# A change to a kernel

A Trainium2 kernel in raw Bass. Each change is traced through the code before it is run; then its result is given, and at the end why.

## The kernel

This version passes the check below. Parts that the changes do not touch are left out, as marked.

~~~python
from contextlib import ExitStack
import numpy as np
import concourse.bass as bass
from concourse import mybir
F32 = mybir.dt.float32
BF16 = mybir.dt.bfloat16
I32 = mybir.dt.int32
ALU = mybir.AluOpType
ACT = mybir.ActivationFunctionType
AX = mybir.AxisListType
P = 128
S = 64
B = 64
H = 16
DH = 8
NT = B * S // P
T = 4
G = NT // T
GB = 2 * T
# ... lines 20 to 31 left out
def columns(widths):
    at, where = 0, {}
# ... lines 34 to 37 left out
class Count:
    def __init__(self, i, per):
        self.i, self.per = i, per
    def __call__(self, n):
        assert 1 <= n <= self.per
        return self.i * self.per + n
class Chain:
    def __init__(self, eng, sem, i, per):
        self.eng, self.sem, self.at, self.n = eng, sem, Count(i, per), 0
    def __call__(self, ins):
        self.n += 1
        ins.then_inc(self.sem, 1)
        self.eng.wait_ge(self.sem, self.at(self.n))
class Norm:
    def __init__(self, sb):
        self.sums, self.stats, self.moments = sb("sums", [P, T, P]), sb("stats", [P, T, 6]), sb("mom", [P, T, 2])
def residual_step(nc, c, norm, step, tile, t, branch, x):
    step(nc.vector.tensor_tensor(norm.sums[:, t, :], branch, x, ALU.add))
    step(nc.vector.bn_stats(norm.stats[:, t, :], norm.sums[:, t, :]))
    nc.vector.tensor_scalar(c["stream"][:, bass.ds(tile, 1), :], norm.sums[:, t, :], 1.0, None, ALU.mult)
    return nc.vector.bn_aggr(norm.moments[:, t, :], norm.stats[:, t, :])
def keep_moments(nc, c, norm, i):
    return nc.vector.tensor_scalar(c["moments"][:, bass.ds(i * T, T), :], norm.moments[:, :, :], 1.0, None, ALU.mult)
def attention_phase(nc, ctx, c, name, cross):
    sb = lambda n, shape, dt=F32: ctx.enter_context(nc.sbuf_tensor(f"{name}_{n}", shape, dt))
# ... lines 63 to 65 left out
    stream, moments, rstd, ps = c["stream"], c["moments"], c["rstd"], c["psum"]
    pre = "c_" if cross else "a_"
    scale = float(DH) ** -0.5
    xs = sb("xs", [P, T, P])
# ... lines 70 to 74 left out
    prob = sb("prob", [P, 2, H, S])
    probT = sb("probT", [P, 2, PAIRS, P])
    top = sb("top", [P, 2, H])
# ... lines 78 to 80 left out
    norm = Norm(sb)
# ... lines 82 to 89 left out
        s["ctx_in"] = sem("ctx_in")
        s["cT_sb"] = sem("cT_sb")
        s["cT_ps"] = sem("cT_ps")
    STEPS = (4 if cross else 5) * T
    with nc.Block() as block:
# ... lines 95 to 102 left out
        def _(pe):
            pe.wait_ge(s["v_ones"], 1)
            with pe.Fori(0, G) as i:
# ... lines 106 to 108 left out
                    last = nc.tensor.transpose(ps[:, 0, t * P:(t + 1) * P], xs[:, t, :], k("ident"))
# ... lines 110 to 113 left out
                        last = nc.tensor.transpose(ps[:, 1, t * P:(t + 1) * P], cs[:, t, :], k("ident"))
# ... lines 115 to 132 left out
                def scores(t):
# ... lines 134 to 145 left out
                    pe.wait_ge(s["exped"], per_tile(t + 1))
# ... lines 147 to 166 left out
                        pe.wait_ge(s["tile_done"], per_tile(t))
                    nc.tensor.transpose(ps[:, 7, 0:P], ao[:, t % 2, :], k("ident")).then_inc(s["aoT_ps"], 1)
# ... lines 169 to 208 left out
        def _(dve):
# ... lines 210 to 214 left out
            with dve.Fori(0, G) as i:
                one, per_tile = Count(i, 1), Count(i, T)
                step = Chain(dve, s["steps"], i, STEPS)
# ... lines 218 to 243 left out
                    dve.wait_ge(s["scores"], per_tile(t + 1))
# ... lines 245 to 248 left out
                        step(nc.vector.tensor_tensor(prob[:, t % 2, :, :], sc, c["relbias"][:, :, :], ALU.add))
# ... lines 250 to 253 left out
                def divide(t):
                    dve.wait_ge(s["pv_ps"], per_tile(t + 1))
                    pv = ps[:, 6, 0:PAIRS * VW].rearrange("p (j v) -> p j v", v=VW)
                    step(nc.vector.reciprocal(inv[:, t % 2, :].rearrange("p (j e) -> p j e", e=2), pv[:, :, 2 * DH:VW]))
                    nc.vector.tensor_tensor(
                        ao[:, t % 2, :].rearrange("p (j e d) -> p j e d", e=2, d=DH),
                        pv[:, :, 0:2 * DH].rearrange("p j (e d) -> p j e d", e=2),
                        inv[:, t % 2, :].rearrange("p (j e) -> p j e", e=2).unsqueeze(3).to_broadcast([P, PAIRS, 2, DH]),
                        ALU.mult).then_inc(s["ao_ready"], 1)
# ... lines 263 to 266 left out
                    residual_step(nc, c, norm, step, i * T + t, t, ps[:, 7, P:2 * P], xs[:, t, :]).then_inc(s["tile_done"], 1)
# ... lines 268 to 276 left out
                dve.wait_ge(s["tile_done"], per_tile(T))
# ... lines 278 to 281 left out
        def _(pool):
            with pool.Fori(0, G) as i:
# ... lines 284 to 288 left out
                else:
                    pool.wait_ge(s["xT_ps"], one(1))
                    nc.gpsimd.tensor_tensor(xs[:, :, :], xs[:, :, :], w("a_bo").unsqueeze(1).to_broadcast([P, T, P]),
                                            ALU.add).then_inc(s["bo_added"], 1)
                pool.wait_ge(s["proj_sb"], one(1))
                for t in range(T):
                    if t >= 2:
                        pool.wait_ge(s["scores"], per_tile(t - 1))
# ... lines 297 to 301 left out
                pool.wait_ge(s["turn_done"], one(1))
# ... lines 303 to 305 left out
        last = nc.vector.tensor_scalar(xs[:, t, :], c["stream"][:, bass.ds(tile, 1), :], c["moments"][:, bass.ds(tile, 1), 0],
                                       c["rstd"][:, bass.ds(tile, 1)], ALU.subtract, ALU.mult)
    return last
def experts_phase(nc, ctx, c, name):
    sb = lambda n, shape, dt=F32: ctx.enter_context(nc.sbuf_tensor(f"{name}_{n}", shape, dt))
# ... lines 311 to 313 left out
    w, ps = c["w"], c["psum"]
    E, F = 8, 64
    C = E * F // P
    xs, xT, norm = sb("xs", [P, T, P]), sb("xT", [P, T * P]), Norm(sb)
    logits, best, gap = sb("logits", [P, T, E]), sb("best", [P, T, E]), sb("gap", [P, T])
    chosen, prob = sb("chosen", [P, T, E]), sb("prob", [P, T, E, F], BF16)
    relu, gated, hid = sb("relu", [P, 2, T * P]), sb("gated", [P, 2, T * P]), sb("hid", [P, C + 1, T * P])
    yT = sb("yT", [P, T * P])
    STEPS = 5 + 2 * T
    with nc.Block() as block:
        @block.tensor
        def _(pe):
            pe.wait_ge(s["pad_zero"], 1)
            with pe.Fori(0, G) as i:
                one, up, down = Count(i, 1), Count(i, C + 1), Count(i, C)
                pe.wait_ge(s["staged"], one(1))
                for t in range(T):
                    last = nc.tensor.transpose(ps[:, 0, t * P:(t + 1) * P], xs[:, t, :], c["const"]("ident"))
# ... lines 332 to 342 left out
                def pick(n):
                    if n == 0:
                        pe.wait_ge(s["prob"], one(1))
# ... lines 346 to 366 left out
                    last = nc.tensor.transpose(ps[:, 7, t * P:(t + 1) * P], yT[:, t * P:(t + 1) * P], c["const"]("ident"))
                last.then_inc(s["y_ps"], 1)
                pe.wait_ge(s["turn_done"], one(1))
        @block.scalar
        def _(act):
            with act.Fori(0, G) as i:
                one, up, down = Count(i, 1), Count(i, C + 1), Count(i, C)
                act.wait_ge(s["xT_ps"], one(1))
                nc.scalar.copy(xT[:, :], ps[:, 0, :]).then_inc(s["xT_sb"], 1)
                act.wait_ge(s["gap"], one(1))
                nc.scalar.activation(gap[:, :], gap[:, :], ACT.Exp).then_inc(s["expgap"], 1)
# ... lines 378 to 396 left out
                nc.scalar.copy(yT[:, :], ps[:, 6, :]).then_inc(s["down_sb"], 1)
                act.wait_ge(s["turn_done"], one(1))
        @block.vector
        def _(dve):
            nc.vector.memset(hid[:, C, :], 0.0).then_inc(s["pad_zero"], 1)
            with dve.Fori(0, G) as i:
                one, up, down = Count(i, 1), Count(i, C + 1), Count(i, C)
                step = Chain(dve, s["steps"], i, STEPS)
                stage_tiles(nc, c, xs, i).then_inc(s["staged"], 1)
# ... lines 406 to 416 left out
                nc.vector.tensor_tensor(prob[:, :, :, :], chosen[:, :, :].unsqueeze(3).to_broadcast([P, T, E, F]),
                                        gap[:, :].unsqueeze(2).unsqueeze(3).to_broadcast([P, T, E, F]), ALU.mult).then_inc(s["prob"], 1)
# ... lines 419 to 424 left out
                for t in range(T):
                    if t == 0:
                        dve.wait_ge(s["y_ps"], one(1))
                    residual_step(nc, c, norm, step, i * T + t, t, ps[:, 7, t * P:(t + 1) * P], xs[:, t, :]).then_inc(s["tile_done"], 1)
                dve.wait_ge(s["tile_done"], Count(i, T)(T))
                assert step.n == STEPS, step.n
                keep_moments(nc, c, norm, i).then_inc(s["turn_done"], 1)
                dve.wait_ge(s["turn_done"], one(1))
def fourier_phase(nc, ctx, c, name):
    sb = lambda n, shape, dt=F32: ctx.enter_context(nc.sbuf_tensor(f"{name}_{n}", shape, dt))
# ... lines 435 to 437 left out
    w, ps = c["w"], c["psum"]
# ... lines 439 to 442 left out
    UPG = T * KU + Q4 * 2
    MAGIC = 1.5 * 2.0 ** 23
    TWO_PI, HALF_PI = 6.2831850, 1.5707962
    xs, xT, norm = sb("xs", [P, T, P]), sb("xT", [P, T * P]), Norm(sb)
# ... lines 447 to 454 left out
    oT, yT = sb("oT", [P, Q4, T * P]), sb("yT", [P, T * P])
# ... lines 456 to 458 left out
    STEPS = UPG + 2 * T
    with nc.Block() as block:
        @block.tensor
        def _(pe):
            pe.wait_ge(s["consts"], 6)
            with pe.Fori(0, G) as i:
                one, per_tile, unit, quarter = Count(i, 1), Count(i, T), Count(i, UPG), Count(i, Q4)
                pe.wait_ge(s["staged"], one(1))
                for t in range(T):
                    last = nc.tensor.transpose(ps[:, 6, t * P:(t + 1) * P], xs[:, t, :], c["const"]("ident"))
# ... lines 469 to 514 left out
                            last = nc.tensor.transpose(ps[:, 6 + n // 4, (n % 4) * P:(n % 4 + 1) * P], kvs[:, q, e, :], c["const"]("ident"))
# ... lines 516 to 543 left out
                for par in range(2):
                    for q in range(Q4):
                        if par == 0:
                            pe.wait_ge(s["o_sb"], quarter(q + 1))
                        at = (par * Q4 + q) * P
# ... lines 549 to 551 left out
                last.then_inc(s["y_ps"], 1)
                pe.wait_ge(s["yT_sb"], one(1))
                for t in range(T):
                    last = nc.tensor.transpose(ps[:, 7, t * P:(t + 1) * P], yT[:, t * P:(t + 1) * P], c["const"]("ident"))
                last.then_inc(s["yt_ps"], 1)
                pe.wait_ge(s["turn_done"], one(1))
        @block.scalar
        def _(act):
# ... lines 560 to 563 left out
            with act.Fori(0, G) as i:
                one, per_tile, unit, quarter = Count(i, 1), Count(i, T), Count(i, UPG), Count(i, Q4)
                act.wait_ge(s["xT_ps"], one(1))
                nc.scalar.copy(xT[:, :], ps[:, 6, :]).then_inc(s["xT_sb"], 1)
                act.wait_ge(s["qkv_ps"], one(1))
                nc.scalar.activation(qT[:, :], ps[:, 4, :], ACT.Identity, bias=qb[:, :], scale=turn_scale)
                nc.scalar.activation(kT[:, :], ps[:, 5, :], ACT.Identity, bias=kb[:, :], scale=turn_scale).then_inc(s["qk_sb"], 1)
                def features(n):
# ... lines 572 to 588 left out
                    nc.scalar.activation(cos, view(wrap[:, n % 2, :]), ACT.Sin, bias=half_pi[:, :], scale=-TWO_PI).then_inc(s["feats"], 1)
                for n in range(UPG):
                    features(n)
                    v = n - T * KU
                    if n < T * KU:
                        if n % 2 == 0 and n >= 2:
# ... lines 595 to 598 left out
                            nc.scalar.copy(kvs[:, :, :, :], ps[:, 4:6, :].rearrange("p a (b e m) -> p (a b) e m", b=2, e=2)).then_inc(s["kv_sb"], 1)
                    elif v == 0:
                        act.wait_ge(s["kv_ps"], per_tile(T))
                        act.wait_ge(s["kvT_ps"], per_tile(T - 1))
                        nc.scalar.copy(kvs[:, :, :, :], ps[:, 4:6, :].rearrange("p a (b e m) -> p (a b) e m", b=2, e=2)).then_inc(s["kv_sb"], 1)
                act.wait_ge(s["y_ps"], one(1))
                nc.scalar.activation(yT[:, :].rearrange("p (t b s) -> p b t s", b=2, s=S),
                                     ps[:, 6, :].rearrange("p (b t s) -> p b t s", b=2, s=S), ACT.Identity,
                                     bias=w("f_bo")).then_inc(s["yT_sb"], 1)
                act.wait_ge(s["turn_done"], one(1))
        @block.vector
        def _(dve):
# ... lines 611 to 613 left out
            with dve.Fori(0, G) as i:
                one, per_tile, unit, quarter = Count(i, 1), Count(i, T), Count(i, UPG), Count(i, Q4)
                step = Chain(dve, s["steps"], i, STEPS)
                stage_tiles(nc, c, xs, i).then_inc(s["staged"], 1)
# ... lines 618 to 652 left out
                for t in range(T):
                    if t == 0:
                        dve.wait_ge(s["yt_ps"], one(1))
                    residual_step(nc, c, norm, step, i * T + t, t, ps[:, 7, t * P:(t + 1) * P], xs[:, t, :]).then_inc(s["tile_done"], 1)
                dve.wait_ge(s["tile_done"], per_tile(T))
                assert step.n == STEPS, step.n
                keep_moments(nc, c, norm, i).then_inc(s["turn_done"], 1)
                dve.wait_ge(s["turn_done"], one(1))
        @block.gpsimd
        def _(pool):
            nc.gpsimd.tensor_tensor(projX[:, :, :], w("f_proj").unsqueeze(1).to_broadcast([P, H, M]),
                                    c["const"]("headmask").unsqueeze(2).to_broadcast([P, H, M]), ALU.mult).then_inc(s["consts"], 1)
def latents_phase(nc, ctx, c, name):
# ... lines 666 to 674 stand in the diff
    keep, drop, bias = sb("keep", [P, NT]), sb("drop", [P, NT]), sb("bias", [P, B])
    A, N = sb("A", [P, H, P]), sb("N", [P, H, P])
    ident, ident16 = c["const"]("ident"), c["ident16"]
    ones16, ones32 = sb("ones16", [P, P], BF16), sb("ones32", [P, P])
    with ExitStack() as early:
        load = lambda n, shape, dt=F32: early.enter_context(nc.sbuf_tensor(f"{name}_{n}", shape, dt))
        mats = load("mats", [P, 4, PAIRS, P])
        cs = load("cs", [P, NT, P])
        mask = load("mask", [P, NT + B], mybir.dt.uint8)
        stats = load("stats2", [P, 4, 6])
        xn = load("xn", [P, 4, P])
        momt = load("momt", [P, 4, 2])
        with nc.Block() as block:
            @block.sync
            def _(sp):
                sp.dma_start(mats[:, :, :, :], c["l_mats"]).then_inc(s["mats_in"], 16)
                sp.dma_start(mask[:, :], c["mask"]).then_inc(s["mats_in"], 16)
                sp.dma_start(cs[:, :, :], c["ctx"]).then_inc(s["ctx_in"], 16)
            @block.tensor
            def _(pe):
                pe.wait_ge(s["mats_in"], 32)
                for h in range(H):
# ... lines 697 to 699 left out
                    r = slice(par * S, par * S + S)
                    at = (h % 8 // 2) * P
                    nc.tensor.matmul(ps[:, par, at:at + P], mats[r, 0, h // 2, :], mats[r, 1, h // 2, :], start=True, stop=True)
                    last = nc.tensor.matmul(ps[:, 2 + par, at:at + P], mats[r, 2, h // 2, :], mats[r, 3, h // 2, :], start=True, stop=True)
# ... lines 704 to 706 left out
            def _(act):
                for q in range(2):
                    act.wait_ge(s["ab_ps"], q + 1)
                    for par in range(2):
                        heads = slice(8 * q + par, 8 * q + 8, 2)
                        nc.scalar.activation(A[:, heads, :], ps[:, par, :].rearrange("p (h d) -> p h d", d=P), ACT.Copy,
                                             scale=0.125).then_inc(s["ab_sb"], 1)
                        nc.scalar.copy(N[:, heads, :], ps[:, 2 + par, :].rearrange("p (h d) -> p h d", d=P)).then_inc(s["ab_sb"], 1)
# ... lines 715 to 718 left out
            def _(dve):
                nc.vector.memset(ones16[:, :], 1.0)
                nc.vector.memset(ones32[:, :], 1.0)
                dve.wait_ge(s["mats_in"], 32)
                nc.vector.tensor_scalar(keep[:, :], mask[:, 0:NT], 1.0, None, ALU.mult)
                nc.vector.tensor_scalar(drop[:, :], mask[:, 0:NT], -1.0, 1.0, ALU.mult, ALU.add)
                nc.vector.tensor_scalar(bias[:, :], mask[:, NT:NT + B], 1e30, 1e30, ALU.mult, ALU.subtract)
                dve.wait_ge(s["ctx_in"], 16)
                with dve.Fori(0, NT // 2) as i:
                    step = Chain(dve, s["prep_steps"], i, 3)
                    for u in range(2):
                        tile = i * 2 + u
                        nc.vector.tensor_scalar(xn[:, u, :], c["stream"][:, bass.ds(tile, 1), :], c["moments"][:, bass.ds(tile, 1), 0],
                                                c["rstd"][:, bass.ds(tile, 1)], ALU.subtract, ALU.mult)
                    step(nc.vector.tensor_scalar(xn[:, 2:4, :], cs[:, bass.ds(i * 2, 2), :], 1.0, None, ALU.mult))
                    nc.vector.tensor_scalar(c["stream"][:, bass.ds(i * 2, 2), :], xn[:, 0:2, :], 1.0, None, ALU.mult)
                    for u in range(4):
                        last = nc.vector.bn_stats(stats[:, u, :], xn[:, u, :])
                    step(last)
                    dve.sem_inc(s["taken"], 1)
                    for u in range(4):
                        last = nc.vector.bn_aggr(momt[:, u, :], stats[:, u, :])
                    step(last)
                    nc.vector.tensor_scalar(mom2[:, bass.ds(i * 2, 2), :], momt[:, 0:2, :], 1.0, None, ALU.mult)
                    nc.vector.tensor_scalar(momc[:, bass.ds(i * 2, 2), :], momt[:, 2:4, :], 1.0, None, ALU.mult).then_inc(s["prep"], 1)
                dve.wait_ge(s["prep"], NT // 2)
                nc.vector.tensor_scalar(rstd2[:, :], mom2[:, :, 1], LN_EPS, None, ALU.add)
                nc.vector.tensor_scalar(rstdc[:, :], momc[:, :, 1], LN_EPS, None, ALU.add).then_inc(s["stats2"], 1)
# ... lines 747 to 764 stand in the diff
            sp.dma_start(craw[:, :, :], c["ctx"][:, 0:T, :]).then_inc(s["ctx_in"], 16)
            with sp.Fori(1, G) as i:
                sp.wait_ge(s["scaled"], i)
# ... lines 768 to 775 stand in the diff
                for t in range(T):
# ... lines 777 to 793 stand in the diff
                        last = nc.tensor.matmul(ps[:, j // 4, (j % 4) * P:(j % 4 + 1) * P], th16[:, b, 2 * j:2 * j + 2, :],
# ... lines 795 to 804 stand in the diff
                    pe.wait_ge(s["diag"], batch(b + 1))
# ... lines 806 to 929 stand in the diff
        "mags mag_ps quant ws_ready staged ss1 root1 x_ready x_ps x_sb h_ps r_sb h_sb g_sb ss2 root2 q_ready q_ps q_sb y_ps "
        "tile_done turn_done steps wsteps taken out1").split()}
    w, ps = c["w"], c["psum"]
    HID = 512
    HC = HID // P
    MAGIC = 1.5 * 2.0 ** 23
    EPS_NORM, EPS_Q = 1e-8, 1e-5
    xs, norm = sb("xs", [P, T, P]), Norm(sb)
    wq, wtmp = sb("wq", [P, 2, HID], BF16), sb("wtmp", [P, 2, HID])
    mags, wmean, wscale, ones = sb("mags", [P, 2]), sb("wmean", [P, 2]), sb("wscale", [P, 2]), sb("ones", [P, P])
    sq, ss1, ss2 = sb("sq", [P, T, HID]), sb("ss1", [P, T]), sb("ss2", [P, T])
    xn, amax, xscale, deq = sb("xn", [P, T, P]), sb("amax", [P, T]), sb("xscale", [P, T]), sb("deq", [P, T])
# ... lines 942 to 944 left out
    hi, hiT = sb("hi", [P, T, HID], BF16), sb("hiT", [P, 2, HID], BF16)
    eps = sb("eps", [P, 1])
    raw = [w("b_w1"), w("b_w2")]
    EARLY, STEPS = 4, 2 * (3 + 6) + 3 * T
    def quantise(link, values, out, scales, deqs, biggest, width, weight_mean):
        wide = lambda a: a.unsqueeze(2).to_broadcast([P, T, width])
        link(nc.vector.tensor_reduce(biggest[:, :], values, AX.X, ALU.max, apply_absolute_value=True))
        link(nc.vector.tensor_scalar(biggest[:, :], biggest[:, :], EPS_Q, None, ALU.max))
        link(nc.vector.reciprocal(scales[:, :], biggest[:, :]))
# ... lines 954 to 957 left out
        return nc.vector.tensor_scalar(out, values, MAGIC, MAGIC, ALU.add, ALU.subtract)
    with nc.Block() as block:
        def down(pe, per_tile, t):
# ... lines 961 to 964 left out
            if t == T - 1:
                last.then_inc(s["y_ps"], 1)
        @block.tensor
        def _(pe):
# ... lines 969 to 971 left out
            with pe.Fori(0, G) as i:
# ... lines 973 to 975 left out
                    last = nc.tensor.matmul(ps[:, 0, t * P:(t + 1) * P], xi[:, t, :], c["ident16"][:, :], start=True, stop=True)
# ... lines 977 to 986 left out
                        last = nc.tensor.matmul(ps[:, 5 + t % 2, n * P:(n + 1) * P], hi[:, t, n * P:(n + 1) * P], c["ident16"][:, :],
                                                start=True, stop=True)
# ... lines 989 to 992 left out
                pe.wait_ge(s["turn_done"], one(1))
        @block.scalar
        def _(act):
            with act.Fori(0, G) as i:
                one, per_tile = Count(i, 1), Count(i, T)
                act.wait_ge(s["staged"], one(1))
# ... lines 999 to 1002 left out
                nc.scalar.activation(ss1[:, :], ss1[:, :], ACT.Sqrt, bias=eps[:, :], scale=1.0 / P).then_inc(s["root1"], 1)
                act.wait_ge(s["x_ps"], one(1))
                nc.scalar.copy(xiT[:, :], ps[:, 0, :]).then_inc(s["x_sb"], 1)
# ... lines 1006 to 1017 left out
                nc.scalar.activation(ss2[:, :], ss2[:, :], ACT.Sqrt, bias=eps[:, :], scale=1.0 / HID).then_inc(s["root2"], 1)
                for t in range(T):
                    act.wait_ge(s["q_ps"], per_tile(t + 1))
                    nc.scalar.copy(hiT[:, t % 2, :], ps[:, 5 + t % 2, :]).then_inc(s["q_sb"], 1)
                act.wait_ge(s["turn_done"], one(1))
        @block.vector
        def _(dve):
            early = Chain(dve, s["wsteps"], 0, EARLY)
# ... lines 1026 to 1039 left out
            with dve.Fori(0, G) as i:
                one, per_tile = Count(i, 1), Count(i, T)
                step = Chain(dve, s["steps"], i, STEPS)
                wide = lambda a, n: a.unsqueeze(2).to_broadcast([P, T, n])
                stage_tiles(nc, c, xs, i).then_inc(s["staged"], 1)
# ... lines 1045 to 1048 left out
                quantise(step, xn[:, :, :], xi[:, :, :], xscale, deq, amax, P, wmean[:, 0:1]).then_inc(s["x_ready"], 1)
                for t in range(T):
                    dve.wait_ge(s["h_sb"], per_tile(t + 1))
                    nc.vector.tensor_scalar(hh[:, t, :], r[:, t, :], w("b_as"), w("b_ab"), ALU.mult, ALU.add).then_inc(s["g_sb"], 1)
# ... lines 1053 to 1056 left out
                quantise(step, hn[:, :, :], hi[:, :, :], hscale, deq2, amax2, HID, wmean[:, 1:2]).then_inc(s["q_ready"], 1)
                dve.wait_ge(s["y_ps"], one(1))
                for t in range(T):
                    step(nc.vector.tensor_scalar(xn[:, t, :], ps[:, 7, t * P:(t + 1) * P], deq2[:, t:t + 1], None, ALU.mult))
                    residual_step(nc, c, norm, step, i * T + t, t, xn[:, t, :], xs[:, t, :]).then_inc(s["tile_done"], 1)
                dve.wait_ge(s["tile_done"], per_tile(T))
                assert step.n == STEPS, step.n
                keep_moments(nc, c, norm, i).then_inc(s["turn_done"], 1)
                dve.wait_ge(s["turn_done"], one(1))
def norm_phase(nc, ctx, c, name):
# ... lines 1067 to 1069 left out
    with nc.Block() as block:
        @block.vector
        def _(dve):
            nc.vector.tensor_scalar(rstd[:, :], c["moments"][:, :, 1], LN_EPS, None, ALU.add).then_inc(var_ready, 1)
            dve.wait_ge(root_ready, 1)
            nc.vector.reciprocal(rstd[:, :], rstd[:, :])
# ... lines 1076 to 1079 left out
def output_phase(nc, ctx, c, out):
    normed = c["sem"]("normed")
    stored = c["sem"]("stored")
    y = ctx.enter_context(nc.sbuf_tensor("y_out", [P, NT, P], F32))
    out = out.rearrange("(n k) s d -> (k s) n d", k=2)
    with nc.Block() as block:
        @block.vector
        def _(dve):
            with dve.Fori(0, NT) as i:
                nc.vector.tensor_scalar(y[:, bass.ds(i, 1), :], c["stream"][:, bass.ds(i, 1), :], c["moments"][:, bass.ds(i, 1), 0],
                                        c["rstd"][:, bass.ds(i, 1)], ALU.subtract, ALU.mult).then_inc(normed, 1)
        @block.sync
        def _(sp):
            with sp.Fori(0, G) as i:
                sp.wait_ge(normed, i * T + T)
                sp.dma_start(out[:, bass.ds(i * T, T), :], y[:, bass.ds(i * T, T), :]).then_inc(stored, 16)
# ... lines 1096 to 1105 stand in the diff
            return taken[-1]
        def phase_end():
            nc.clear_and_free_semaphores(taken)
            nc.all_engine_barrier()
# ... lines 1110 to 1133 stand in the diff
            def _(dve):
                nc.vector.memset(c["moments"][:, :, :], 0.0)
                nc.vector.memset(c["rstd"][:, :], 1.0)
        phases = [lambda x: attention_phase(nc, x, c, "a", False), lambda x: attention_phase(nc, x, c, "c", True),
# ... lines 1138 to 1143 stand in the diff
                phase(own)
                norm_phase(nc, own, c, f"n{n}")
                phase_end()
        with ExitStack() as own:
            output_phase(nc, own, c, out)
def laid_out(inp):
    f = {k: np.asarray(v) for k, v in inp.items()}
    col = lambda v: np.reshape(v, (-1, 1))
    rows = lambda v: np.broadcast_to(np.reshape(v, (1, -1)), (P, np.size(v)))
    turned = lambda wt: wt.reshape(H, 2, DH // 2, P)[:, ::-1].reshape(P, P).T
    w = {
        "a_wq": f["L0_attn_Wq"].T, "a_wk": f["L0_attn_Wk"].T, "a_wv": f["L0_attn_Wv"].T, "a_wo": f["L0_attn_Wo"].T,
        "a_bq": col(f["L0_attn_bq"]), "a_bk": col(f["L0_attn_bk"]), "a_bv": rows(f["L0_attn_bv"]), "a_bo": rows(f["L0_attn_bo"]),
# ... lines 1157 to 1165 left out
    w["f_proj"] = np.tile(f["L1_attn_proj_mat"], (H, 1))
# ... lines 1167 to 1197 left out
def kernel(**inputs):
# ... lines 1199 to 1202 left out
    ins = {n: nc.dram_tensor(f"in_{n}", a.shape, mybir.dt.from_np(a.dtype), kind="ExternalInput").ap() for n, a in arrays.items()}
# ... lines 1204 to 1206 left out
~~~

## The check

Each version is built for the chip and then run in the instruction-level simulator with its race detector on. The run must end, and the outputs must be finite and agree with the reference within bounds. A version can fail by a data race, a semaphore race, a deadlock, NaN or inf, wrong values, a read of memory that it has not written, or a refusal by the build. The simulator fills memory that was never written with NaN and refuses most reads of bytes that still belong to an earlier tile.

## Change 1, to the kernel above

~~~diff
--- before.py
+++ after.py
@@ -666,9 +666,9 @@
     sb = lambda n, shape, dt=F32: ctx.enter_context(nc.sbuf_tensor(f"{name}_{n}", shape, dt))
     s = {n: c["sem"](f"{name}_{n}") for n in (
         "mats_in ab_ps ab_sb stats2 root2 ctx_in prep prep_steps consts staged scaled latT_ps latT_sb ctxT_ps XT_sb X_ps X_sb "
-        "th_ps th_sb th16 rough top diag scores exped px_ps px_sb recip y_ps yT_sb yt_ps steps tile_done turn_done pool_steps taken").split()}
+        "th_ps th_sb th16 rough top diag scores exped sums share px_ps px_sb recip y_ps yT_sb yt_ps steps tile_done turn_done pool_steps taken XT16").split()}
     w, ps = c["w"], c["psum"]
-    xs, norm = sb("xs", [P, T, P]), Norm(sb)
+    norm = Norm(sb)
     lat, cx = sb("lat", [P, T, P]), sb("cx", [P, T, P])
     mom2, momc = sb("mom2", [P, NT, 2]), sb("momc", [P, NT, 2])
     rstd2, rstdc = sb("rstd2", [P, NT]), sb("rstdc", [P, NT])
@@ -747,18 +747,20 @@
                 dve.wait_ge(s["root2"], 1)
                 nc.vector.reciprocal(rstd2[:, :], rstd2[:, :])
                 nc.vector.reciprocal(rstdc[:, :], rstdc[:, :])
-    bias_now = sb("bias_now", [P, GB])
+    bias_now = sb("bias_now", [P, 2, GB])
     craw = sb("craw", [P, T, P])
-    gx = sb("gx", [P, 4, T, P])
+    gx = sb("gx", [P, 2, T, P])
     XT, XT16 = sb("XT", [P, GB, 2, S]), sb("XT16", [P, GB, 2 * S], BF16)
     X = sb("X", [P, GB, P])
     th, th16 = sb("th", [P, GB, H, S]), sb("th16", [P, GB, H, S], BF16)
     top, diag = sb("top", [P, 2, PAIRS]), sb("diag", [P, PAIRS, P], BF16)
-    prob = sb("prob", [P, 2, 2, 512])
+    prob = sb("prob", [P, 4, 2, 512])
     recip = sb("recip", [P, 2, 512])
+    share = sb("share", [P, 2, 2, 2, 512])
     px = sb("px", [P, H, GB, S])
     yT = sb("yT", [P, T * P])
     STEPS = 2 * T
+    BP = GB // 2
     with nc.Block() as block:
         @block.sync
         def _(sp):
@@ -768,8 +770,8 @@
                 sp.dma_start(craw[:, :, :], c["ctx"][:, bass.ds(i * T, T), :]).then_inc(s["ctx_in"], 16)
         @block.tensor
         def _(pe):
-            with pe.Fori(0, G) as i:
-                one, batch, head = Count(i, 1), Count(i, GB), Count(i, H)
+            def heads(g):
+                one, head = Count(g, 1), Count(g, H)
                 pe.wait_ge(s["staged"], one(1))
                 for t in range(T):
                     nc.tensor.transpose(ps[:, 0, t * P:(t + 1) * P], lat[:, t, :], ident)
@@ -777,17 +779,21 @@
                     last = nc.tensor.transpose(ps[:, 1, t * P:(t + 1) * P], cx[:, t, :], ident)
                 last.then_inc(s["latT_ps"], 1)
                 pe.wait_ge(s["XT_sb"], one(1))
-                for b in range(GB):
-                    last = nc.tensor.transpose(ps[:, 2 + b // 4, (b % 4) * P:(b % 4 + 1) * P], XT[:, b, :, :], ident)
-                last.then_inc(s["X_ps"], 1)
                 for h in range(H):
                     if h >= 4:
                         pe.wait_ge(s["th_sb"], head(h - 3))
-                    nc.tensor.matmul(ps[:, 4 + h % 4, :], A[:, h, :], XT[:, :, 1, :], start=True, stop=True).then_inc(s["th_ps"], 1)
+                    nc.tensor.matmul(ps[:, h % 4, :], A[:, h, :], XT[:, :, 1, :], start=True, stop=True).then_inc(s["th_ps"], 1)
+            def keys_back(g):
+                for b in range(GB):
+                    last = nc.tensor.transpose(ps[:, 4 + b // 4, (b % 4) * P:(b % 4 + 1) * P], XT[:, b, :, :], ident)
+                last.then_inc(s["X_ps"], 1)
+            def main(g):
+                one, batch, head, pair = Count(g, 1), Count(g, GB), Count(g, H), Count(g, BP)
                 def rough(b):
                     if b == 0:
-                        pe.wait_ge(s["X_sb"], one(1))
-                        pe.wait_ge(s["th16"], one(1))
+                        pe.wait_ge(s["th_sb"], head(H))
+                        pe.wait_ge(s["th16"], head(H))
+                        pe.wait_ge(s["XT16"], one(1))
                     else:
                         pe.wait_ge(s["top"], batch(b))
                     for j in range(PAIRS):
@@ -795,10 +801,7 @@
                                                 XT16[:, b, :], start=True, stop=True)
                     last.then_inc(s["rough"], 1)
                 def scores(b):
-                    if b == 0:
-                        pe.wait_ge(s["X_sb"], one(1))
-                        pe.wait_ge(s["th_sb"], head(H))
-                    else:
+                    if b >= 1:
                         pe.wait_ge(s["exped"], batch(b))
                     for q in range(2):
                         nc.tensor.matmul(ps[:, 2 + q, :], XT[:, b, :, :], th[:, b, 8 * q:8 * q + 8, :], start=True, stop=False)
@@ -806,124 +809,212 @@
                     for q in range(2):
                         last = nc.tensor.matmul(ps[:, 2 + q, :], ones16[:, :], diag[:, 4 * q:4 * q + 4, :], start=False, stop=True)
                     last.then_inc(s["scores"], 1)
+                def sums(p):
+                    pe.wait_ge(s["exped"], batch(2 * p + 2))
+                    if p >= 2:
+                        pe.wait_ge(s["recip"], pair(p - 1))
+                    for b in range(2):
+                        for q in range(2):
+                            at = 32 * (2 * b + q)
+                            last = nc.tensor.matmul(ps[at:at + 32, 6 + p % 2, :], ones32[:, 0:32], prob[:, (2 * p + b) % 4, q, :],
+                                                    start=True, stop=True)
+                    last.then_inc(s["sums"], 1)
                 def gather(b):
-                    pe.wait_ge(s["exped"], batch(b + 1))
-                    if b >= 1:
+                    if b == 0:
+                        pe.wait_ge(s["X_sb"], one(1))
+                    else:
                         pe.wait_ge(s["px_sb"], batch(b))
                     for q in range(2):
-                        nc.tensor.matmul(ps[:, 6 + q, :], ones32[:, :], prob[:, b % 2, q, :], start=True, stop=True)
-                    for q in range(2):
-                        last = nc.tensor.matmul(ps[:, 4 + q, :], X[:, b, :], prob[:, b % 2, q, :], start=True, stop=True)
+                        last = nc.tensor.matmul(ps[:, 4 + q, :], X[:, b, :], prob[:, b % 4, q, :], start=True, stop=True)
                     last.then_inc(s["px_ps"], 1)
                 rough(0)
                 for b in range(GB):
                     scores(b)
                     if b + 1 < GB:
                         rough(b + 1)
-                    if b >= 1:
-                        gather(b - 1)
-                gather(GB - 1)
+                    if b % 2 == 0 and b >= 2:
+                        gather(b - 2)
+                    if b % 2 == 1:
+                        sums(b // 2)
+                        if b >= 3:
+                            gather(b - 2)
+                def close(b):
+                    gather(b)
+                return close
+            def finish(g, close):
+                one, batch = Count(g, 1), Count(g, GB)
+                close(GB - 2)
+                close(GB - 1)
                 pe.wait_ge(s["px_sb"], batch(GB))
                 for h in range(H):
-                    last = nc.tensor.matmul(ps[:, 2, :], N[:, h, :], px[:, h, :, :], start=(h == 0), stop=(h == H - 1))
+                    last = nc.tensor.matmul(ps[:, 6, :], N[:, h, :], px[:, h, :, :], start=(h == 0), stop=(h == H - 1))
                 last.then_inc(s["y_ps"], 1)
                 pe.wait_ge(s["yT_sb"], one(1))
                 for t in range(T):
-                    last = nc.tensor.transpose(ps[:, 3, t * P:(t + 1) * P], yT[:, t * P:(t + 1) * P], ident)
+                    last = nc.tensor.transpose(ps[:, 7, t * P:(t + 1) * P], yT[:, t * P:(t + 1) * P], ident)
                 last.then_inc(s["yt_ps"], 1)
-                pe.wait_ge(s["turn_done"], one(1))
+            heads(0)
+            keys_back(0)
+            with pe.Fori(0, G - 1) as g:
+                close = main(g)
+                heads(g + 1)
+                finish(g, close)
+                keys_back(g + 1)
+                pe.wait_ge(s["turn_done"], Count(g, 1)(1))
+            finish(G - 1, main(G - 1))
         @block.scalar
         def _(act):
-            with act.Fori(0, G) as i:
-                one, batch, head = Count(i, 1), Count(i, GB), Count(i, H)
+            def heads(g):
+                one, head = Count(g, 1), Count(g, H)
                 act.wait_ge(s["latT_ps"], one(1))
                 nc.scalar.copy(XT[:, :, 1, :], ps[:, 0, :].rearrange("p (b s) -> p b s", s=S))
                 nc.scalar.copy(XT[:, :, 0, :], ps[:, 1, :].rearrange("p (b s) -> p b s", s=S)).then_inc(s["XT_sb"], 1)
                 for h in range(H):
                     act.wait_ge(s["th_ps"], head(h + 1))
-                    nc.scalar.copy(th[:, :, h, :], ps[:, 4 + h % 4, :].rearrange("p (b s) -> p b s", s=S)).then_inc(s["th_sb"], 1)
+                    nc.scalar.copy(th[:, :, h, :], ps[:, h % 4, :].rearrange("p (b s) -> p b s", s=S)).then_inc(s["th_sb"], 1)
+                    if h == 0:
+                        act.wait_ge(s["XT_sb"], one(1))
+                        nc.scalar.copy(XT16[:, :, :], XT[:, :, :, :].rearrange("p b a s -> p b (a s)")).then_inc(s["XT16"], 1)
+            def main(g):
+                batch = Count(g, GB)
                 for b in range(GB):
                     act.wait_ge(s["scores"], batch(b + 1))
-                    if b >= 2:
-                        act.wait_ge(s["px_ps"], batch(b - 1))
-                    nc.scalar.activation(prob[:, b % 2, :, :], ps[:, 2:4, :], ACT.Exp,
-                                         bias=bias_now[:, b:b + 1]).then_inc(s["exped"], 1)
-                act.wait_ge(s["y_ps"], one(1))
-                nc.scalar.copy(yT[:, :], ps[:, 2, :]).then_inc(s["yT_sb"], 1)
-                act.wait_ge(s["turn_done"], one(1))
+                    if b >= 4:
+                        act.wait_ge(s["px_ps"], batch(b - 3))
+                    nc.scalar.activation(prob[:, b % 4, :, :], ps[:, 2:4, :], ACT.Exp,
+                                         bias=bias_now[:, 0, b:b + 1]).then_inc(s["exped"], 1)
+            def finish(g):
+                act.wait_ge(s["y_ps"], Count(g, 1)(1))
+                nc.scalar.copy(yT[:, :], ps[:, 6, :]).then_inc(s["yT_sb"], 1)
+            heads(0)
+            with act.Fori(0, G - 1) as g:
+                main(g)
+                heads(g + 1)
+                finish(g)
+                act.wait_ge(s["turn_done"], Count(g, 1)(1))
+            main(G - 1)
+            finish(G - 1)
         @block.vector
         def _(dve):
-            with dve.Fori(0, G) as i:
-                one, batch, head = Count(i, 1), Count(i, GB), Count(i, H)
-                step = Chain(dve, s["steps"], i, STEPS)
-                dve.wait_ge(s["ctx_in"], 16 * i + 32)
-                nc.vector.tensor_scalar(xs[:, :, :], c["stream"][:, bass.ds(i * T, T), :], 1.0, None, ALU.mult)
-                nc.vector.tensor_scalar(bias_now[:, :], bias[:, bass.ds(i * GB, GB)], 1.0, None, ALU.mult)
-                for t in range(T):
-                    tile = i * T + t
+            def prepare(g, after):
+                if after is not None:
+                    dve.wait_ge(s["latT_ps"], after)
+                dve.wait_ge(s["ctx_in"], 16 * g + 32)
+                for t in range(T):
+                    tile = g * T + t
                     nc.vector.tensor_scalar(lat[:, t, :], c["stream"][:, bass.ds(tile, 1), :], mom2[:, bass.ds(tile, 1), 0],
                                             rstd2[:, bass.ds(tile, 1)], ALU.subtract, ALU.mult)
                 for t in range(T):
-                    tile = i * T + t
+                    tile = g * T + t
                     last = nc.vector.tensor_scalar(cx[:, t, :], craw[:, t, :], momc[:, bass.ds(tile, 1), 0],
                                                    rstdc[:, bass.ds(tile, 1)], ALU.subtract, ALU.mult)
                 last.then_inc(s["scaled"], 1)
-                dve.wait_ge(s["X_ps"], one(1))
-                nc.vector.tensor_copy(X[:, :, :], ps[:, 2:4, :].rearrange("p a (b d) -> p (a b) d", d=P)).then_inc(s["X_sb"], 1)
+            def heads(g):
+                head = Count(g, H)
+                for h in range(H):
+                    dve.wait_ge(s["th_sb"], head(h + 1))
+                    nc.vector.tensor_copy(th16[:, :, h, :], th[:, :, h, :]).then_inc(s["th16"], 1)
+            def divide(g, b):
+                batch = Count(g, GB)
+                dve.wait_ge(s["px_ps"], batch(b + 1))
+                dve.wait_ge(s["share"], Count(g, 2 * GB)(2 * b + 2))
+                nc.vector.tensor_tensor(px[:, :, b, :], ps[:, 4:6, :].rearrange("p a (h s) -> p (a h) s", s=S),
+                                        share[:, (b // 2) % 2, b % 2, :, :].rearrange("p a (h s) -> p (a h) s", s=S),
+                                        ALU.mult).then_inc(s["px_sb"], 1)
+            def main(g, prepare_next):
+                one, batch, pair = Count(g, 1), Count(g, GB), Count(g, BP)
                 def row_tops(b):
                     dve.wait_ge(s["rough"], batch(b + 1))
                     nc.vector.tensor_reduce(top[:, b % 2, :], ps[:, 0:2, :].rearrange("p a (j n) -> p (a j) n", n=P), AX.X, ALU.max,
                                             negate=True).then_inc(s["top"], 1)
-                def divide(b):
-                    dve.wait_ge(s["px_ps"], batch(b + 1))
-                    nc.vector.reciprocal(recip[:, :, :], ps[:, 6:8, :]).then_inc(s["recip"], 1)
-                    dve.wait_ge(s["recip"], batch(b + 1))
-                    nc.vector.tensor_tensor(px[:, :, b, :], ps[:, 4:6, :].rearrange("p a (h s) -> p (a h) s", s=S),
-                                            recip[:, :, :].rearrange("p a (h s) -> p (a h) s", s=S), ALU.mult).then_inc(s["px_sb"], 1)
+                def invert(p):
+                    dve.wait_ge(s["sums"], pair(p + 1))
+                    if p >= 2:
+                        dve.wait_ge(s["share"], Count(g, 2 * GB)(4 * p - 4))
+                    nc.vector.reciprocal(recip[:, p % 2, :], ps[:, 6 + p % 2, :]).then_inc(s["recip"], 1)
                 row_tops(0)
+                dve.wait_ge(s["X_ps"], one(1))
+                nc.vector.tensor_copy(X[:, :, :], ps[:, 4:6, :].rearrange("p a (b d) -> p (a b) d", d=P)).then_inc(s["X_sb"], 1)
+                row_tops(1)
                 for b in range(GB):
-                    if b + 1 < GB:
-                        row_tops(b + 1)
-                    if b >= 1:
-                        divide(b - 1)
-                divide(GB - 1)
+                    if b + 2 < GB:
+                        row_tops(b + 2)
+                    if b % 2 == 0 and b >= 2:
+                        divide(g, b - 2)
+                    if b % 2 == 1:
+                        invert(b // 2)
+                        if b >= 3:
+                            divide(g, b - 2)
+                    if b == 1 and prepare_next:
+                        prepare(g + 1, one(1))
+            def finish(g):
+                step = Chain(dve, s["steps"], g, STEPS)
+                divide(g, GB - 2)
+                divide(g, GB - 1)
                 for t in range(T):
                     if t == 0:
-                        dve.wait_ge(s["yt_ps"], one(1))
-                    residual_step(nc, c, norm, step, i * T + t, t, ps[:, 3, t * P:(t + 1) * P], xs[:, t, :]).then_inc(s["tile_done"], 1)
-                dve.wait_ge(s["tile_done"], Count(i, T)(T))
+                        dve.wait_ge(s["yt_ps"], Count(g, 1)(1))
+                    residual_step(nc, c, norm, step, g * T + t, t, ps[:, 7, t * P:(t + 1) * P],
+                                  c["stream"][:, bass.ds(g * T + t, 1), :]).then_inc(s["tile_done"], 1)
+                dve.wait_ge(s["tile_done"], Count(g, T)(T))
                 assert step.n == STEPS, step.n
-                keep_moments(nc, c, norm, i).then_inc(s["turn_done"], 1)
-                dve.wait_ge(s["turn_done"], one(1))
+                keep_moments(nc, c, norm, g).then_inc(s["turn_done"], 1)
+            prepare(0, None)
+            nc.vector.tensor_scalar(bias_now[:, 0, :], bias[:, 0:GB], 1.0, None, ALU.mult)
+            heads(0)
+            with dve.Fori(0, G - 1) as g:
+                main(g, True)
+                dve.wait_ge(s["exped"], Count(g, GB)(GB))
+                nc.vector.tensor_scalar(bias_now[:, 0, :], bias[:, bass.ds((g + 1) * GB, GB)], 1.0, None, ALU.mult)
+                heads(g + 1)
+                finish(g)
+                dve.wait_ge(s["turn_done"], Count(g, 1)(1))
+            main(G - 1, False)
+            finish(G - 1)
         @block.gpsimd
         def _(pool):
             wide = lambda a: a.unsqueeze(1).to_broadcast([P, T, P])
-            with pool.Fori(0, G) as i:
-                one, batch, head = Count(i, 1), Count(i, GB), Count(i, H)
-                prep = Chain(pool, s["pool_steps"], i, 3)
-                pool.wait_ge(s["scaled"], one(1))
+            def prepare(g):
+                prep = Chain(pool, s["pool_steps"], g, 3)
+                pool.wait_ge(s["scaled"], Count(g, 1)(1))
                 nc.gpsimd.tensor_tensor(gx[:, 0, :, :], lat[:, :, :], wide(w("l_g2")), ALU.mult)
                 prep(nc.gpsimd.tensor_tensor(gx[:, 1, :, :], cx[:, :, :], wide(w("l_g1")), ALU.mult))
                 nc.gpsimd.tensor_tensor(lat[:, :, :], gx[:, 0, :, :], wide(w("l_b2")), ALU.add)
                 prep(nc.gpsimd.tensor_tensor(cx[:, :, :], gx[:, 1, :, :], wide(w("l_b1")), ALU.add))
-                group = lambda a: a[:, bass.ds(i * T, T)].unsqueeze(2).to_broadcast([P, T, P])
-                nc.gpsimd.tensor_tensor(gx[:, 2, :, :], cx[:, :, :], group(keep), ALU.mult)
-                prep(nc.gpsimd.tensor_tensor(gx[:, 3, :, :], lat[:, :, :], group(drop), ALU.mult))
-                nc.gpsimd.tensor_tensor(cx[:, :, :], gx[:, 2, :, :], gx[:, 3, :, :], ALU.add).then_inc(s["staged"], 1)
-                pool.wait_ge(s["XT_sb"], one(1))
-                pool.sem_inc(s["taken"], 1)
-                nc.gpsimd.tensor_copy(XT16[:, :, :], XT[:, :, :, :].rearrange("p b a s -> p b (a s)"))
-                pool.wait_ge(s["th_sb"], head(H))
-                pool.sem_inc(s["taken"], 1)
-                last = nc.gpsimd.tensor_copy(th16[:, :, :, :], th[:, :, :, :])
-                last.then_inc(s["th16"], 1)
+                group = lambda a: a[:, bass.ds(g * T, T)].unsqueeze(2).to_broadcast([P, T, P])
+                nc.gpsimd.tensor_tensor(gx[:, 0, :, :], cx[:, :, :], group(keep), ALU.mult)
+                prep(nc.gpsimd.tensor_tensor(gx[:, 1, :, :], lat[:, :, :], group(drop), ALU.mult))
+                nc.gpsimd.tensor_tensor(cx[:, :, :], gx[:, 0, :, :], gx[:, 1, :, :], ALU.add).then_inc(s["staged"], 1)
+            def main(g, prepare_next):
+                batch, pair = Count(g, GB), Count(g, BP)
+                def spread(p):
+                    pool.wait_ge(s["recip"], pair(p + 1))
+                    if p >= 2:
+                        pool.wait_ge(s["px_sb"], batch(2 * p - 2))
+                    pool.sem_inc(s["taken"], 1)
+                    for b in range(2):
+                        for q in range(2):
+                            at = 32 * (2 * b + q)
+                            nc.gpsimd.partition_broadcast(share[:, p % 2, b, q, :], recip[at:at + 1, p % 2, :], P
+                                                          ).then_inc(s["share"], 1)
+                            pool.wait_ge(s["share"], Count(g, 2 * GB)(4 * p + 2 * b + q + 1))
+                            pool.sem_inc(s["taken"], 1)
                 for b in range(GB):
                     pool.wait_ge(s["top"], batch(b + 1))
                     if b >= 1:
                         pool.wait_ge(s["scores"], batch(b))
                     nc.gpsimd.tensor_tensor(diag[:, :, :], ident16[:, :].unsqueeze(1).to_broadcast([P, PAIRS, P]),
                                             top[:, b % 2, :].unsqueeze(2).to_broadcast([P, PAIRS, P]), ALU.mult).then_inc(s["diag"], 1)
-                pool.wait_ge(s["turn_done"], one(1))
+                    if b % 2 == 0 and b >= 2:
+                        spread(b // 2 - 1)
+                    if b == 3 and prepare_next:
+                        prepare(g + 1)
+                spread(BP - 1)
+            prepare(0)
+            with pool.Fori(0, G - 1) as g:
+                main(g, True)
+                pool.wait_ge(s["turn_done"], Count(g, 1)(1))
+            main(G - 1, False)
 def bitlinear_phase(nc, ctx, c, name):
     sb = lambda n, shape, dt=F32: ctx.enter_context(nc.sbuf_tensor(f"{name}_{n}", shape, dt))
     s = {n: c["sem"](f"{name}_{n}") for n in (
@@ -1096,10 +1187,14 @@
             sp.wait_ge(stored, 16 * G)
 def build(nc, ins, out, upto=6, start=0):
     where_w, n_w = columns(WEIGHTS)
+    n_early = where_w["l_g1"][0]
     where_c, n_c = columns(CONST)
     with ExitStack() as ctx:
         sb = lambda n, shape, dt=F32: ctx.enter_context(nc.sbuf_tensor(n, shape, dt))
-        weights, const = sb("weights", [P, n_w]), sb("const", [P, n_c])
+        late, const = sb("late_weights", [P, n_w - n_early]), sb("const", [P, n_c])
+        def weight(n):
+            lo, hi = where_w[n]
+            return early[:, lo:hi] if hi <= n_early else late[:, lo - n_early:hi - n_early]
         taken = []
         def semaphore(n):
             taken.append(nc.alloc_semaphore(name=n))
@@ -1110,24 +1205,28 @@
             taken.clear()
         c = {
             "sem": semaphore,
-            "w": lambda n: weights[:, slice(*where_w[n])], "const": lambda n: const[:, slice(*where_c[n])],
+            "w": weight, "const": lambda n: const[:, slice(*where_c[n])],
             "stream": sb("stream", [P, NT, P]), "moments": sb("moments", [P, NT, 2]), "rstd": sb("rstd", [P, NT]),
-            "bq_scaled": sb("bq_scaled", [P, 1]), "relbias": sb("relbias", [P, H, S]), "ident16": sb("ident16", [P, P], BF16),
+            "bq_scaled": sb("bq_scaled", [P, 1]), "ident16": sb("ident16", [P, P], BF16),
             "psum": ctx.enter_context(nc.psum_tensor("psum", [P, 8, 512], F32)),
             "l_mats": ins["l_mats"], "mask": ins["mask"],
             "ctx": ins["ctx"].rearrange("(n k) s d -> (k s) n d", k=2),
         }
         loaded = ctx.enter_context(nc.semaphore("loaded"))
+        early_room = ExitStack()
+        early = early_room.enter_context(nc.sbuf_tensor("early_weights", [P, n_early], F32))
+        c["relbias"] = early_room.enter_context(nc.sbuf_tensor("relbias", [P, H, S], F32))
         with nc.Block() as block:
             @block.sync
             def _(sp):
-                sp.dma_start(weights[:, :], ins["weights"]).then_inc(loaded, 16)
+                sp.dma_start(early[:, :], ins["weights"][:, 0:n_early]).then_inc(loaded, 16)
+                sp.dma_start(late[:, :], ins["weights"][:, n_early:n_w]).then_inc(loaded, 16)
                 sp.dma_start(c["stream"][:, :, :], ins["x"].rearrange("(n k) s d -> (k s) n d", k=2)).then_inc(loaded, 16)
             @block.scalar
             def _(act):
                 act.dma_start(const[:, :], ins["const"]).then_inc(loaded, 16)
                 act.dma_start(c["relbias"][:, :, :], ins["relbias"]).then_inc(loaded, 16)
-                act.wait_ge(loaded, 64)
+                act.wait_ge(loaded, 80)
                 nc.scalar.copy(c["ident16"][:, :], c["const"]("ident"))
                 nc.scalar.mul(c["bq_scaled"][:, :], c["w"]("a_bq"), float(DH) ** -0.5)
             @block.vector
@@ -1138,6 +1237,8 @@
                   lambda x: experts_phase(nc, x, c, "e"), lambda x: fourier_phase(nc, x, c, "f"),
                   lambda x: latents_phase(nc, x, c, "l"), lambda x: bitlinear_phase(nc, x, c, "b")]
         for n, phase in enumerate(phases[:upto]):
+            if n == 4:
+                early_room.close()
             if n < start:
                 continue
             with ExitStack() as own:
~~~

### Trace

**1. The diff, hunk by hunk.**
- Hunk 1: semaphores `sums`, `share`, `XT16` added; `xs` removed.
- Hunk 2: `bias_now` [P,2,GB], `gx` halved, `prob` four slots, new `share` [P,2,2,2,512], `BP`=4.
- Hunks 3 to 6 (PE): `heads`, `keys_back`, `main`, `finish`, pipelined one group ahead. Banks: transposes 0/1, th 0-3, rough 0/1, scores 2/3, gather and keys 4/5, sums 6/7, y 6, yt 7.
- Same hunk, ACT: also casts `XT16`. DVE: casts `th16`, prepares g+1, inverts one bank per pair. Pool: `partition_broadcast` into `share`.
- Hunks 7 to 9: weights split into `early_weights` and `late_weights`; `relbias` moves; `loaded` waits for 80; early room closes at n==4.

**2. Counts.** NT=32, G=8, GB=8, H=16. The loop covers g=0..6; group 7 is the tail. `Count(g, 2*GB)` gives 16 `share` increments per group, which is four spreads of four. `divide(b)` asks for 2b+2: b=0 asks 2, b=3 asks 8, b=7 asks 16. `invert(2)` asks 4 and `invert(3)` asks 8. All lie within the range. `steps` gets 2*T=8 per group and `pool_steps` gets 3, as `Chain` expects. `ctx_in` reaches 16 from the early block, 32 from the first craw load, then 16 for each `sp` trip; `prepare(g)` asks 16g+32. The counts agree.

**3. Can the engines block each other in main?** Trip b=1 on DVE: `row_tops(3)` needs rough(3), which PE issues after scores(2). That needs diag 3, which Pool issues before `spread(0)`. `invert(0)` then meets sums(0), already issued, and Pool's `spread(0)` proceeds.
At b=3, Pool's `prepare(g+1)` waits for `scaled`, from DVE b=1; DVE waited only for the current `latT_ps` and the craw load.
Middle: PE's gather(1) wants px_sb 1, which is divide(0), on DVE after row_tops(4). PE issues rough(4) before gather(1), and share 2 came from spread(0). sums(2) wants exped 6; exp(5) wants px_ps 2, gather(1), already issued; recip 1 is done.
Last: sums(3) wants exped 8, and exp(7) wants px_ps 4, gather(3), issued at PE b=5. Spread(3) wants recip 4 and px_sb 4, both available. No cycle in main.

**4. The overlap at the group's end.** PE `heads(g+1)` waits for `staged`, from Pool b=3. DVE waits for exped 8, runs `heads(g+1)` on `th_sb`, then divide(6). ACT heads needs only PE heads. PE finish then does gather(6), wanting px_sb 6, which DVE main's divide(5) supplied. ACT finish follows ACT heads, so y_ps, yT_sb and yt_ps complete. The order is consistent on every engine.

**5. PSUM banks.** Do the new transposes in 0/1 hit `row_tops(7)`? PE scores(7) waits diag 8, Pool's diag(7) waits top 8, so that read has finished. Do th matmuls in 2/3 hit exp(7)? `sums(3)` waits exped 8. rough(0) and scores(0) follow `th_sb` head(16), so ACT has left banks 0-3. `keys_back(g+1)` in 4/5 follows px_sb batch(8), and gather(0) waits X_sb. y in 6 and yt in 7 follow px_sb 8, which depends on share 16 and hence recip 4, so both inverts have read. sums(0) and sums(1) of the next group follow `turn_done`, after the residual read of bank 7; bank 6 was read before yT_sb.

**6. SBUF reuse.** exp(b) into `prob[b%4]` waits px_ps b-3, meaning gather(b-4); the matching sums precedes that gather on PE, and the Trainium skill's tensor engine page says MATMULs complete in program order. Across groups ACT has waited y_ps. `XT`, `XT16`, `th` and `th16` are rewritten after latT_ps, th_ps or th_sb of g+1, all behind the last scores of g. `X` is rewritten after X_ps, behind gather(7). `share[p%2]` waits px_sb 2p-2, covering divides to 2p-3; p=0,1 follow turn_done. `recip[p%2]` waits share 4p-4; p=0,1 of the next group follow divide(7)'s share 16. `top[b%2]` follows rough(b), behind scores(b-1) and thus diag(b-1).
`lat` and `cx` are rewritten after latT_ps. Within a group, `gx` reuse sits behind the `prep` waits: gx[0]'s reader before the rewrite is the lat add, older than the signalled cx add on the same cores and partitions.

**7. Does gather read `prob` without its own wait?** gather(0) follows sums(0), which waited exped 2; gather(6) and gather(7) follow sums(3), exped 8. Closed.

**8. bias_now.** The rewrite follows exped 8 of g; ACT's next read follows scores of g+1, which goes through diag and top from later DVE work. Slot 1 is never read.

**9. The sums.** lhsT `ones32[:, 0:32]` gives M=32, output `ps[at:at+32]` at 0, 32, 64, 96. The skill's PSUM page makes the zero region bank × written quadrants, so the four `start=True` matmuls do not disturb each other, and all 128 partitions are filled before `reciprocal`. Row `at`=32(2b+q) matches `share[:, p%2, b, q, :]`, and divide reads [(b//2)%2, b%2]. Values agree.

**10. Operands.** `divide` has one PSUM input. Pool touches only SBUF. `partition_broadcast` takes recip[at:at+1] at partitions 0, 32, 64 or 96; the Trainium skill does not say which starts it takes. residual_step's x is now [P,1,P] beside [P,P] in tensor_tensor; elsewhere tensor_scalar mixes those shapes, and the element counts match. Both remain small risks for the build.

**11. The removed final waits.** After group 7 nothing waits turn_done before norm_phase reads `moments` in a new Block. The printed early Block likewise ends with an unsignalled `reciprocal(rstdc)`, read by the following Block, so the kernel relies on a Block's end to order work. Its implementation is not printed; this leaves slight doubt.
The residual's x now comes straight from `stream`, and each tile is read under `step` before its overwrite; `prepare(g+1)` touches other tiles.

**12. Weights and space.** Five DMAs give 80. Phase index 4 is latents, after attention, cross, experts and fourier; `relbias` is read in attention. The WEIGHTS order is left out; latents and bitlinear names must not precede l_g1. The closing happens after phase_end's barrier. Latents grows by 8+16-4-2 = 18 KiB; its large tiles and the stream come to about 175 KiB, with weights and constants on top, and relbias plus the early weights return space. That lies clear of 208 KiB by the visible parts.

**13. Weighing.** No fault was found. The riskiest new access is Pool's rewrite of `share` while DVE divides, closed by `pool.wait_ge(s["px_sb"], batch(2 * p - 2))`. The remaining doubt is the broadcast's operand rules and the unsignalled end. The forecast is a pass.

Verdict before the run: it passes the check (chance of passing: 77 in 100).

### Result

The version passed the check.

## Why change 1 passed

A near version failed with a data race:

~~~text
PsumBankConflict: PSUM bank conflict (core 0): Activation READ(psum) and the earlier DVE READ(psum) both use PSUM bank 0, partitions 0-31, and nothing orders them: the earlier instruction is DVE instruction #1902 and engine Activation is only synchronized with DVE instructions through #1900.
Prior Instruction I-3436 : DVE TensorCopy wait:S[l_th_ps]>=1 out=[dt.bfloat16@l_th16_set:[[8192, 128], [1024, 8], [1, 64]]] in=[dt.float32@psum_set:[[4096, 128], [1, 512]]]  update:S[l_th16]++1
Current Instruction I-3245 : ACT TensorCopy wait:S[l_th_ps]>=1 out=[dt.float32@l_th_set:[[8192, 128], [1024, 8], [1, 64]]] in=[dt.float32@psum_set:[[4096, 128], [1, 512]]]  update:S[l_th_sb]++1
~~~

From that version to this one (the hunks that bear on the fault; 2 others are left out):

~~~diff
--- before.py
+++ after.py
@@ -783,5 +783,4 @@
                     if h >= 4:
                         pe.wait_ge(s["th_sb"], head(h - 3))
-                        pe.wait_ge(s["th16"], head(h - 3))
                     nc.tensor.matmul(ps[:, h % 4, :], A[:, h, :], XT[:, :, 1, :], start=True, stop=True).then_inc(s["th_ps"], 1)
             def keys_back(g):
@@ -914,10 +913,10 @@
                 head = Count(g, H)
                 for h in range(H):
-                    dve.wait_ge(s["th_ps"], head(h + 1))
-                    nc.vector.tensor_copy(th16[:, :, h, :], ps[:, h % 4, :].rearrange("p (b s) -> p b s", s=S)).then_inc(s["th16"], 1)
+                    dve.wait_ge(s["th_sb"], head(h + 1))
+                    nc.vector.tensor_copy(th16[:, :, h, :], th[:, :, h, :]).then_inc(s["th16"], 1)
             def divide(g, b):
                 batch = Count(g, GB)
                 dve.wait_ge(s["px_ps"], batch(b + 1))
-                dve.wait_ge(s["share"], batch(b + 1))
+                dve.wait_ge(s["share"], Count(g, 2 * GB)(2 * b + 2))
                 nc.vector.tensor_tensor(px[:, :, b, :], ps[:, 4:6, :].rearrange("p a (h s) -> p (a h) s", s=S),
                                         share[:, (b // 2) % 2, b % 2, :, :].rearrange("p a (h s) -> p (a h) s", s=S),
~~~

The easiest place to break is the `th16` cast, which now runs on DVE while ACT evacuates the same products. In the near version DVE waited on `th_ps` and copied from `ps[:, h % 4, :]`, and ACT copied the same bank after the same wait. One increment released both engines and nothing ordered them. The message names that pair: DVE I-3436 and Activation I-3245, each with `wait:S[l_th_ps]>=1`, both reading PSUM bank 0.

The deciding rule is in the message and in the Trainium skill's PSUM page: two engines on one bank and quadrant at once collide, reads against reads included. There the page reports an error status and mostly wrong data on the chip. This kernel on a chip: not run.

The passing version writes `dve.wait_ge(s["th_sb"], head(h + 1))` and `nc.vector.tensor_copy(th16[:, :, h, :], th[:, :, h, :])`. DVE thus starts after ACT's copy has completed and reads SBUF, so ACT is the only reader of these banks in `heads`. PE's `pe.wait_ge(s["th_sb"], head(h - 3))` is then enough before it rewrites bank `h % 4`, and the dropped PE wait on `th16` is not needed. `rough(0)` still waits for `th16` at `head(H)` before using the cast.

The trace in hindsight. The forecast was right. Step 4 came nearest to the deciding point: DVE "runs `heads(g+1)` on `th_sb`". Step 5 treats ACT as the reader of the th products in banks 0-3, but no step asks whether ACT and DVE could read one th bank together, or says that the cast's source is `th` in SBUF. The real risk was therefore closed only in part.



The result settles, for the build and simulator, the broadcast's start partitions and the [P,1,P] operand of step 10, the end without a `turn_done` wait of step 11, and the space and weight order of step 12. Step 12 rested on left-out widths, step 11 on unprinted Block behaviour.

To carry over. When a second engine takes over a cast of a matmul result, check that it does not read the PSUM bank on the same semaphore as the first reader; two reads of one bank and quadrant by different engines also need an order, or the second must read the SBUF copy.
